# A change to a kernel

A Trainium2 kernel in raw Bass. Each change is traced through the code before it is run; then its result is given, and at the end why.

## The inputs

From the reference program:

~~~python
kernel_name = 'mk_seq_postln_d2_jaxref_r8_2346e7'
~~~

The reference program's inputs, by name, type and shape:

~~~text
L0_attn_x: float32 [4, 512, 128]
L0_attn_A_log: float32 [1, 1, 64]
L0_attn_Dmat: float32 [64, 128]
L0_attn_W_in: float32 [256, 128]
L0_attn_b_in: float32 [256]
L0_attn_W_xp: float32 [64, 128]
L0_attn_b_xp: float32 [64]
L0_attn_W_out: float32 [128, 128]
L0_attn_b_out: float32 [128]
L0_attn_gamma: float32 [128]
L0_attn_beta: float32 [128]
L0_ffn_gate_w: float32 [64, 128]
L0_ffn_gate_bias: float32 [64]
L0_ffn_Wg: float32 [64, 88, 128]
L0_ffn_Wu: float32 [64, 88, 128]
L0_ffn_Wd: float32 [64, 128, 88]
L0_ffn_Sg: float32 [176, 128]
L0_ffn_Su: float32 [176, 128]
L0_ffn_Sd: float32 [128, 176]
L1_attn_Wq: float32 [128, 128]
L1_attn_bq: float32 [128]
L1_attn_Wk: float32 [128, 128]
L1_attn_bk: float32 [128]
L1_attn_Wv: float32 [128, 128]
L1_attn_bv: float32 [128]
L1_attn_Wo: float32 [128, 128]
L1_attn_bo: float32 [128]
L1_ffn_k0: bool [256, 512]
L1_ffn_k1: bool [512, 512]
L1_ffn_k2: bool [512, 128]
L1_ffn_s0: float32 []
L1_ffn_s1: float32 []
L1_ffn_s2: float32 []
~~~

## The kernel

This version passes the check below. Parts that the changes do not touch are left out, as marked.

~~~python
from contextlib import ExitStack
import concourse.bass as bass
from concourse import mybir
P = 128
ALU = mybir.AluOpType
ACT = mybir.ActivationFunctionType
F32 = mybir.dt.float32
BF16 = mybir.dt.bfloat16
U8 = mybir.dt.uint8
U32 = mybir.dt.uint32
I32 = mybir.dt.int32
AX_X = mybir.AxisListType.X
EPS = 1e-5
ROUTED_SCALE = 2.5
HEADS = 16
GROUPS = 8
GROUPS_KEPT = 4
TOP_K = 8
STAGE = 9
def build(nc, x, a_log, dmat, w_in, b_in, w_xp, b_xp, w_out, b_out, gamma, beta,
          gate_w, gate_bias, w_gu, w_d, w_sh, w_shd, w_qkv, b_qk, b_v, w_o, b_o, k0, k1, k2, s012, ident, out):
    B, L, M = x.shape
    T = B * L
    NT = T // P
    TB = L // P
# ... lines 26 to 31 left out
    HT = NT // 2
    BODY = 16
    NBH = -(-(T // 2 * TOP_K + E * (P - 1)) // (P * BODY)) * BODY
    BODIES = NBH // BODY
    NB = 2 * NBH
    NPAIR = NB // 2
    assert NBH <= P
    AHEAD = 8
    HD = M // HEADS
    HG = 4
# ... lines 42 to 47 stand in the diff
    F = k1.shape[0]
    FC = F // P
    with ExitStack() as ctx:
        def sb(name, shape, dt=F32):
            return ctx.enter_context(nc.sbuf_tensor(name, shape, dt))
        def sem(name):
            return ctx.enter_context(nc.semaphore(name))
        xt = sb("xt", [P, NT, M])
        xT = sb("xT", [P, T])
        tmp = sb("tmp", [P, NT, M])
        xb = sb("xb", [P, NT, M])
# ... lines 59 to 67 left out
        idf = sb("idf", [P, P])
# ... lines 69 to 76 left out
        b_qk_s = sb("b_qk_s", [P, 2])
        rows = sb("rows", [P, 3, M])
# ... lines 79 to 89 left out
        before = sb("before", [P, GROUPS, GROUPS])
# ... lines 91 to 94 left out
        tri, onesb = sb("tri", [P, P], BF16), sb("onesb", [P, P], BF16)
# ... lines 96 to 108 left out
        xbT = sb("xbT", [P, 2, 2, P])
        wsh_s = sb("wsh_s", [P, 2 * I2])
        wshd_s = sb("wshd_s", [P, 2, M])
        w_qkv_s = sb("w_qkv_s", [P, 3 * M])
        w_o_s = sb("w_o_s", [P, M])
        kb = sb("kb", [P, 2, F], U8)
        kb1 = sb("kb1", [P, FC, F], U8)
        kb2 = sb("kb2", [P, FC, M], U8)
        s_row = sb("s_row", [P, 3])
# ... lines 118 to 120 left out
        SH = 2 * HEADS
        half = SH * L // 2
        qst = arena[:, 0:half].bitcast(BF16).rearrange("p (h n) -> p h n", h=SH)
        kst = arena[:, half:2 * half].bitcast(BF16).rearrange("p (h n) -> p h n", h=SH)
# ... lines 125 to 128 left out
        gb2 = arena[:, 2 * half:2 * half + 3 * TOP_K * M].rearrange("p (s k m) -> p s k m", k=TOP_K, m=M)
        vt = big[:, 0].rearrange("p (i m c) -> p i m c", i=NGR, m=TB)
# ... lines 131 to 134 left out
        kf = arena[:, 2 * half:2 * half + F + FC * F + FC * M]
        w0 = kf[:, 0:F]
        w1 = kf[:, F:F + FC * F].rearrange("p (c n) -> p c n", c=FC)
        w2 = kf[:, F + FC * F:].rearrange("p (c n) -> p c n", c=FC)
        qf, qr, oT = (t[:].rearrange("p t e -> p (t e)").rearrange("p (o n) -> p o n", o=2) for t in (sc, ra, ch))
        parts = places[:].rearrange("p a n -> p (a n)").rearrange("p (o c n) -> p o c n", o=2, c=NP)
        vs = keep[:].rearrange("p t e -> p (t e)").rearrange("p (k m h c) -> p k m h c", k=2, m=TB, h=HG)
        mx = sb("mx", [P, 2, HG * TB])
        mr = sb("mr", [P, 2, HG * TB])
        mp = sb("mp", [P, 2, P // (HG * TB), HG * TB], BF16)
        zeros = sb("zeros", [P, 4 * M])
        mT = sb("mT", [NP * HG * TB, 2, P], BF16)
# ... lines 147 to 153 stand in the diff
        s_st, s_rstd, s_v, s_p, s_xn = sem("s_st"), sem("s_rstd"), sem("s_v"), sem("s_p"), sem("s_xn")
        s_tr, s_trs = sem("s_tr"), sem("s_trs")
        s_xz, s_xzs, s_u, s_h = sem("s_xz"), sem("s_xzs"), sem("s_u"), sem("s_h")
        s_y, s_ys, s_yo, s_xb = sem("s_y"), sem("s_ys"), sem("s_yo"), sem("s_xb")
        s_lg, s_lgs, s_rw = sem("s_lg"), sem("s_lgs"), sem("s_rw")
        s_zero, s_cum, s_pos, s_idx, s_eid, s_tab = (sem(n) for n in ("s_zero", "s_cum", "s_pos", "s_idx", "s_eid", "s_tab"))
        ld, stq, g_in = ([sem(f"{n}{r}") for r in range(4)] for n in ("ld", "stq", "g_in"))
        s_sc, g2_in = ([sem(f"{n}{r}") for r in range(k)] for n, k in (("s_sc", 2), ("g2_in", 3)))
        rows_back, comb = sem("rows_back"), sem("comb")
# ... lines 163 to 189 stand in the diff
            sp.dma_start(idf[:], ident).then_inc(s_w, 16)
            for q in range(B):
                sp.dma_start(xt[:, TB * q:TB * q + TB, :], x.rearrange(tiled, p=P)[:, TB * q:TB * q + TB, :]).then_inc(s_x, 16)
                sp.wait_ge(s_x, 16 * q + 16)
            for dst, src in ((w_in_s[:], w_in), (w_xp_s[:], w_xp), (dmat_s[0:S], dmat), (dmat_s[S:2 * S], dmat),
                             (w_out_s[:], w_out), (gamma_s[:], gamma), (beta_s[:], beta), (b_in_s[:], b_in),
                             (b_xp_s[0:S], b_xp), (b_xp_s[S:2 * S], b_xp), (decay[0:S], a_log), (decay[S:2 * S], a_log),
                             (gate_s[:], gate_w), (bias_row[:], gate_bias.broadcast_to([P, E])),
                             (rows[:, 0], b_out.broadcast_to([P, M]))):
                sp.dma_start(dst, src).then_inc(s_w, 16)
            sp.wait_ge(s_const, 1)
            for f in range(2):
                sp.dma_start(xd[f].rearrange("(p b c) m -> p b (c m)", p=P, c=4),
                             zeros[:].unsqueeze(1).broadcast_to([P, NBH // 4, 4 * M])).then_inc(s_zero, 16)
# ... lines 204 to 207 left out
            for dst, src in ((rows[:, 1], b_v.broadcast_to([P, M])), (rows[:, 2], b_o.broadcast_to([P, M])),
# ... lines 209 to 211 left out
                sp.dma_start(dst, src).then_inc(s_wa, 16)
            if STAGE >= 2:
# ... lines 214 to 216 left out
                sp.wait_ge(s_sc[0], 16 * HT * TOP_K)
                xq, oq = ([a.rearrange("(q j p) m -> p q j m", j=4, p=P) for a in d] for d in (xd, od))
                QH = NBH // 4
                def quads(q, done, src, dst, store):
                    for r in range(4):
                        if src is not None:
                            sp.wait_ge(xt_ready, done * 2 + (2 * r + 2))
                            sp.dma_start(xin[:, r], src[:, bass.ds(q + r, 1)].rearrange("p a j m -> p (a j) m")).then_inc(ld[r], 16)
                        sp.wait_ge(acc_done, done * 2 + (2 * r + 4))
                        sp.dma_start(dst[:, bass.ds(store + r, 1)].rearrange("p a j m -> p (a j) m"), ob[:, r]).then_inc(stq[r], 16)
                for r in range(4):
                    sp.dma_start(xin[:, r], xq[0][:, r]).then_inc(ld[r], 16)
                with sp.Fori(0, BODIES - 1) as j:
                    q = sp.snap(j * 4)
                    quads(q + 4, q, xq[0], oq[0], q)
                sp.wait_ge(s_sc[1], 16 * HT * TOP_K)
                quads(0, QH - 4, xq[1], oq[0], QH - 4)
                with sp.Fori(0, BODIES - 1) as j:
                    q = sp.snap(j * 4)
# ... lines 236 to 251 stand in the diff
                    for c in range(NP):
                        sp.dma_start(kst[KD + c:KD + c + 1, hd:hd + HG, :].rearrange("p h n -> p (h n)"),
# ... lines 254 to 259 stand in the diff
                        if i == GB * (b - 1) + 1:
                            stacked(sp, b)
            sp.wait_ge(s_out, 1)
            sp.dma_start(out.rearrange(tiled, p=P), xt[:]).then_inc(s_out, 16)
            sp.wait_ge(s_out, 17)
            sp.wait_ge(s_we, 64)
            sp.wait_ge(s_zero, 32)
            sp.wait_ge(s_wa, 16 * 9)
        @block.gpsimd
        def _(pool):
            pn = [0]
            def own(ins):
                pn[0] += 1
                ins.then_inc(s_p, 1)
                pool.wait_ge(s_p, pn[0])
# ... lines 275 to 296 left out
            pool.sem_inc(s_const, 1)
            def rstd_of(k):
                pool.wait_ge(s_st, k + 1)
                q = k % B
                r = rstd[:, TB * q:TB * q + TB]
                own(pool.tensor_scalar(r, mv[:, TB * q:TB * q + TB, 1], EPS, None, ALU.add))
                pool.tensor_tensor(r, r, minus_half[:], ALU.pow).then_inc(s_rstd, 1)
            for q in range(B):
                rstd_of(q)
            pool.wait_ge(s_w, 16 * 16)
            own(pool.tensor_tensor(xb[:], xt[:], xt[:], ALU.add))
            pool.tensor_tensor(xb[:], xb[:], rows[:, 0:1].broadcast_to([P, NT, M]), ALU.add).then_inc(s_xb, 1)
            for q in range(B, 2 * B):
                rstd_of(q)
            if STAGE < 2:
                return
            pool.wait_ge(s_zero, 32)
            for f in range(2):
                pool.wait_ge(s_idx, f + 1)
                pool.wait_ge(s_xn, B + 2 * f + 2)
                for t in range(HT * f, HT * f + HT):
# ... lines 318 to 323 stand in the diff
                                            in_offset=bass.IndirectOffsetOnAxis(ap=idx[:, t, k:k + 1], axis=0)).then_inc(landed, 16)
            for r in range(4):
                pool.wait_ge(stq[r], 16 * BODIES)
            for t in range(HT):
                if t >= 4:
                    pool.wait_ge(comb, TOP_K * (t - 3))
                bring(0, t, gb[:, t % 4], g_in[t % 4])
                pool.wait_ge(g_in[t % 4], 16 * TOP_K * (t // 4 + 1))
                pool.sem_inc(rows_back, 1)
            for q in range(2 * B, 2 * B + 2):
                rstd_of(q)
            for r in range(4):
                pool.wait_ge(stq[r], 32 * BODIES)
# ... lines 337 to 391 stand in the diff
        def _(act):
            act.wait_ge(s_w, 16 * 16)
            act.activation(decay[:], decay[:], ACT.Exp).then_inc(s_decay, 1)
            act.wait_ge(s_decay, 1)
            act.activation(decay[:], decay[:], ACT.Exp, scale=-1.0).then_inc(s_decay, 1)
            act.activation(idb[:], idf[:], ACT.Copy).then_inc(s_idb, 1)
            def turned(k, dst, **how):
                act.wait_ge(s_tr, k + 1)
                act.activation(dst, ps[:, k % B, :], ACT.Identity, **how).then_inc(s_trs, 1)
            for b in range(B):
                turned(b, xT[:, L * b:L * b + L], scale=gamma_s[:], bias=beta_s[:])
            for b in range(B):
                for o, (dst, f) in enumerate(((xpT, ACT.Silu), (zT, ACT.Sigmoid))):
                    act.wait_ge(s_xz, 2 * b + o + 1)
                    act.activation(dst[:, b], ps[:, 4 + (2 * b + o) % 4, :], f, bias=b_in_s[:, o:o + 1]).then_inc(s_xzs, 1)
# ... lines 407 to 414 left out
            for t in range(NT + 2):
# ... lines 416 to 418 left out
                if 1 <= t <= NT:
                    act.wait_ge(th_ready, t)
                    act.activation(hmT[0:KI, (t - 1) % 2], ps[0:KI, 4 + (t - 1) % 2, 0:2 * P].rearrange("p (a i) -> p a i", a=2), ACT.Copy).then_inc(th_copied, 1)
            def act_pair(s, u):
                if not isinstance(s, int) or 1 <= s <= NPAIR:
# ... lines 424 to 426 left out
                if not isinstance(s, int) or 2 <= s <= NPAIR + 1:
                    act.wait_ge(th_ready, s + (NT - 1))
                    act.activation(hmT[0:KI, u % 2], ps[0:KI, 4 + u % 2, 0:2 * P].rearrange("p (a i) -> p a i", a=2), ACT.Copy).then_inc(th_copied, 1)
            for u in range(8):
                act_pair(u, u)
            with act.Fori(1, NB // BODY) as j:
                s0 = act.snap(j * 8)
                for u in range(8):
# ... lines 435 to 452 stand in the diff
                    if h == 0:
                        act.wait_ge(pv_done, TB * i + (mt + 1))
                    act.activation(ering[:, HG * (mt % 2) + h], ps[:, 4 + h % 2, :], ACT.Exp, scale=SCALE).then_inc(exp_ready, 1)
# ... lines 456 to 471 stand in the diff
            act_group(NGR - 2, 0)
            act_group(NGR - 1, 1)
            for b in range(B):
                turned(3 * B + b, xT[:, L * b:L * b + L])
            if STAGE < 4:
                return
            for b in range(B):
                turned(4 * B + b, xT[:, L * b:L * b + L])
            act.wait_ge(s_kf, 1)
            for b in range(B):
                for layer, dst in enumerate((h1, h2)):
                    for c in range(FC):
                        n = (2 * b + layer) * FC + c
                        act.wait_ge(s_f, n + 1)
                        act.activation(dst[:, c], ps[:, c, :], ACT.Relu, scale=s_row[:, layer:layer + 1]).then_inc(s_fs, 1)
        @block.vector
        def _(v):
            vn = [0]
            def own(ins):
                vn[0] += 1
                ins.then_inc(s_v, 1)
                v.wait_ge(s_v, vn[0])
            def stats(src, q):
                for t in range(TB * q, TB * q + TB):
                    ins = v.bn_stats(st[:, t], src[:, t])
                own(ins)
                for t in range(TB * q, TB * q + TB):
                    ins = v.bn_aggr(mv[:, t], st[:, t])
                ins.then_inc(s_st, 1)
            def normalise(dst, src, k):
                q = k % B
                v.wait_ge(s_rstd, k + 1)
                v.wait_ge(s_st, k + 1)
                for t in range(TB * q, TB * q + TB):
                    ins = v.tensor_scalar(dst[:, t], src[:, t], mv[:, t, 0:1], rstd[:, t:t + 1], ALU.subtract, ALU.mult)
                ins.then_inc(s_xn, 1)
            own(v.memset(cnt[:, 0:2], 0.0))
            v.sem_inc(acc_done, 2)
            v.sem_inc(s1_free, 2)
            v.sem_inc(exp_ready, 2)
            v.sem_inc(pv_done, 2)
# ... lines 513 to 613 left out
            if STAGE < 2:
                v.wait_ge(s_xn, 2 * B)
                v.sem_inc(s_out, 1)
                return
            for t in range(NT + 2):
                if t < NT:
                    v.wait_ge(sg_ready, t + 1)
                    v.tensor_tensor(hm[:, t % 2, :, 0:I], sg[:, t % 2], ps[:, 2 + t % 2, I2:2 * I2].rearrange("p (a i) -> p a i", a=2),
                                    ALU.mult).then_inc(hm_ready, 1)
                if t >= 2:
                    v.wait_ge(d_ready, t - 1)
                    v.tensor_tensor(xb[:, t - 2], ps[:, 6 + t % 2, 0:M], xt[:, t - 2], ALU.add).then_inc(s_sh, 1)
# ... lines 626 to 630 left out
            def dve_pair(s, u, earlier=0):
                static = isinstance(s, int)
                if not static or s < NPAIR:
                    v.wait_ge(xt_ready, s + 1)
                    v.tensor_copy(xbT[:, u % 2], ps[:, u % 2, 0:2 * P].rearrange("p (a m) -> p a m", a=2)).then_inc(x_copied, 1)
                if not static or 1 <= s <= NPAIR:
                    v.wait_ge(sg_ready, s + NT)
                    v.tensor_tensor(hm[:, (u - 1) % 2, :, 0:I], sg[:, (u - 1) % 2],
                                    ps[:, 2 + (u - 1) % 2, 0:2 * I2].rearrange("p (a i) -> p a i", a=2)[:, :, I:I2], ALU.mult).then_inc(hm_ready, 1)
                if not static or 3 <= s:
                    quad, part = (u - 3) // 2 % 4, (u - 3) % 2
                    if part == 0 and (not static or s >= 11):
                        v.wait_ge(stq[quad], 16 * ((s - 3) // 8) if static else earlier * 16 + (32 if u >= 3 else 16))
                    v.wait_ge(d_ready, s + (NT - 2))
                    v.tensor_copy(ob[:, quad, 2 * part:2 * part + 2], ps[:, 6 + (u - 3) % 2, 0:2 * M].rearrange("p (a m) -> p a m", a=2)).then_inc(acc_done, 1)
# ... lines 646 to 649 left out
            def add_row(t, k):
                if k >= 1:
                    v.wait_ge(comb, t * TOP_K + k)
                ts = bass.ds(t, 1)
                v.scalar_tensor_tensor(out=tmp[:, ts], in0=gb[:, bass.ds(t % 4, 1), k], scalar=wk[:, ts, k], in1=(tmp if k else xb)[:, ts],
                                       op0=ALU.mult, op1=ALU.add).then_inc(comb, 1)
            with v.Fori(0, BODIES) as j:
                s0 = v.snap(j * 8 + 16)
                for u in range(8):
                    dve_pair(s0 + u, u, j)
            with v.Fori(0, BODIES - 2) as t:
                s0 = v.snap(t * 8 + (8 * BODIES + 16))
                v.wait_ge(rows_back, t + 1)
# ... lines 663 to 670 stand in the diff
                        v.wait_ge(rows_back, t + 1)
# ... lines 672 to 714 stand in the diff
                    v.wait_ge(max_in, 16 * NP * i - 16 * NP)
                v.tensor_copy(mT[:, k], ps[0:NP * HG * TB, 7, 0:P // 2].bitcast(BF16)).then_inc(mT_copied, 1)
            def norm_out(i, k):
                v.wait_ge(o_turn, i + 1)
                turnedv = ps[:, 7].rearrange("p (m h c) -> p m h c", m=TB, h=HG)
                v.reciprocal(rc[:], turnedv[:, :, :, HD]).then_inc(rc_done, 1)
                v.wait_ge(rc_done, i + 1)
# ... lines 722 to 750 stand in the diff
            dve_group(NGR - 2, 0)
            dve_group(NGR - 1, 1)
            norm_out(NGR - 1, 1)
            v.wait_ge(s_xb, 2)
            add_and_norm(3 * B, s_pr, 4, xb)
            if STAGE < 4:
                v.wait_ge(s_xn, 4 * B)
                v.sem_inc(s_out, 1)
                return
            for q in range(B):
                v.wait_ge(s_fo, q + 1)
                own(v.scalar_tensor_tensor(out=tmp[:, TB * q:TB * q + TB], in0=ps[:, 4 + q].rearrange("p (t m) -> p t m", m=M),
                                           scalar=s_row[:, 2:3], in1=xt[:, TB * q:TB * q + TB], op0=ALU.mult, op1=ALU.add))
                stats(tmp, q)
                normalise(xt, tmp, 4 * B + q)
            v.wait_ge(s_xn, 5 * B)
            v.sem_inc(s_out, 1)
        @block.tensor
        def _(pe):
            pe.wait_ge(s_w, 16)
            def turn(k, src):
                if k >= B:
                    pe.wait_ge(s_trs, k - B + 1)
                for t in range(TB):
                    ins = pe.transpose(ps[:, k % B, P * t:P * t + P], src(TB * (k % B) + t), idf[:])
                ins.then_inc(s_tr, 1)
            for b in range(B):
                pe.wait_ge(s_xn, b + 1)
                turn(b, lambda t: tmp[:, t])
            pe.wait_ge(s_w, 16 * 16)
            for b in range(B):
                pe.wait_ge(s_trs, b + 1)
# ... lines 783 to 825 left out
            for t in range(NT + 2):
# ... lines 827 to 833 left out
                if t >= 2:
# ... lines 835 to 839 left out
                    ins.then_inc(d_ready, 1)
            def pe_pair(s, u, expert):
                static = isinstance(s, int)
                if not static or s < NPAIR:
                    quad, part = u // 2, u % 2
                    if part == 0:
                        pe.wait_ge(ld[quad], 16 * (s // 8) + 16 if static else s // 8 * 16 + 16)
# ... lines 847 to 860 left out
                if not static or 3 <= s:
# ... lines 862 to 866 left out
                    ins.then_inc(d_ready, 1)
            def experts_of(first, blocks):
                _, got = nc.values_load_multi_w_load_instructions(
                    tab[0:1, bass.ds(first + (AHEAD + blocks[0]), len(blocks))], engines=[mybir.EngineType.PE],
# ... lines 871 to 875 left out
            for u in range(8):
                pe_pair(u, u, chosen)
            with pe.Fori(1, NB // BODY) as j:
                chosen = experts_of(j * BODY, range(-6, 14))
                s0 = pe.snap(j * 8)
                for u in range(8):
                    pe_pair(s0 + u, u, chosen)
# ... lines 883 to 908 stand in the diff
                return bass.ds(i % (2 * GB) * HG + h, 1)
            def flat(ap):
                return ap.rearrange("p a n -> p (a n)")
            def max_scores(i, h, c):
                if c % 2 == 0:
                    pe.wait_ge(s1_free, 2 * HG * i + (2 * h + c // 2 + 1))
                ins = pe.matmul(ps[:, c, :], flat(kst[0:KD, head(i, h), P * c:P * c + P]), flat(qst[0:KD, head(i, h), :]),
                                start=True, stop=True)
                if c % 2:
                    ins.then_inc(s1_ready, 1)
            def scores(i, mt, h):
                if mt == 0 and h == 0:
                    pe.wait_ge(max_in, 16 * NP * i + 16 * NP)
                pe.wait_ge(exp_ready, HG * TB * i + (HG * mt + h + 1))
                pe.matmul(ps[:, 4 + h % 2, :], flat(qst[0:KS, head(i, h), P * mt:P * mt + P]), flat(kst[0:KS, head(i, h), :]),
                          start=True, stop=True).then_inc(s2_ready, 1)
            def values(i, k, mt):
                if mt == 0:
                    pe.wait_ge(vs_ready, i + 1)
                    if not isinstance(i, int) or i >= 1:
                        pe.wait_ge(o_evac, i)
                pe.wait_ge(exp_ready, HG * TB * i + (HG * (mt + 1) + 2))
# ... lines 931 to 933 left out
                ins.then_inc(pv_done, 1)
            def turn_max(i, k):
                pe.wait_ge(split_done, i + 1)
                if not isinstance(i, int) or i >= 3:
                    pe.wait_ge(o_norm, i - 2)
                pe.transpose(ps[:, 7, 0:P // 2].bitcast(BF16), mp[:, k].rearrange("p c n -> p (c n)"), idb[:]).then_inc(mT_ready, 1)
            def turn_out(i, k):
                pe.wait_ge(o_evac, i + 1)
                if not isinstance(i, int) or i + 2 < NGR:
                    pe.wait_ge(mT_copied, i + 3)
                else:
                    pe.wait_ge(o_norm, i)
                for c in range(TB):
                    ins = pe.transpose(ps[:, 7, P * c:P * c + P], oT[:, k, P * c:P * c + P], idf[:])
                ins.then_inc(o_turn, 1)
            def pe_group(i, k):
# ... lines 950 to 976 stand in the diff
            turn_max(0, 0)
            for h in range(HG):
                for c in range(TB):
# ... lines 980 to 988 stand in the diff
            pe_group(NGR - 2, 0)
            pe_group(NGR - 1, 1)
            turn_out(NGR - 2, 0)
            turn_out(NGR - 1, 1)
            for b in range(B):
                pe.wait_ge(o_norm, GB * (b + 1))
                turn(3 * B + b, lambda t: ot[:, t])
            for b in range(B):
                pe.wait_ge(s_trs, 3 * B + b + 1)
                for t in range(TB):
                    ins = pe.matmul(ps[:, 4 + b, P * t:P * t + P], xT[:, L * b + P * t:L * b + P * t + P], w_o_s[:], start=True, stop=True)
# ... lines 1000 to 1002 left out
            for b in range(B):
                pe.wait_ge(s_xn, 3 * B + b + 1)
# ... lines 1005 to 1007 left out
            pe.wait_ge(s_kf, 1)
            pe.wait_ge(s_trs, 5 * B)
# ... lines 1010 to 1058 left out
~~~

## The check

Each version is built for the chip and then run in the instruction-level simulator with its race detector on. The run must end, and the outputs must be finite and agree with the reference within bounds. A version can fail by a data race, a semaphore race, a deadlock, NaN or inf, wrong values, a read of memory that it has not written, or a refusal by the build. The simulator fills memory that was never written with NaN and refuses most reads of bytes that still belong to an earlier tile.

## Change 1, to the kernel above

~~~diff
--- before.py
+++ after.py
@@ -42,6 +42,9 @@
     GB = HEADS // HG
     NGR = B * GB
     SCALE = float(M) ** -0.5
+    TURN_AFTER = {2: 2, 4: 3}
+    QKV_AFTER = {2: 3, 3: 5}
+    HEAD_GROUPS = 6
     NP = 3
     KD = 96
     KS = KD + NP
@@ -147,7 +150,7 @@
         rc = sb("rc", [P, TB, HG])
         ps = ctx.enter_context(nc.psum_tensor("ps", [P, 8, 512], F32))
         xd, od = ([nc.dram_tensor(f"{n}{f}", (NBH * P, M), F32, kind="Internal").ap() for f in range(2)] for n in ("xd", "od"))
-        scr = nc.dram_tensor("scr", (2, NP, P, B, L), BF16, kind="Internal").ap()
+        scr = nc.dram_tensor("scr", (2, B, HEADS, NP, HD, L), BF16, kind="Internal").ap()
         s_x = sem("s_x")
         s_w, s_we, s_wa, s_wf = sem("s_w"), sem("s_we"), sem("s_wa"), sem("s_wf")
         s_idb, s_const, s_decay = sem("s_idb"), sem("s_const"), sem("s_decay")
@@ -163,27 +166,35 @@
         xt_ready, x_copied, s_sh = sem("xt_ready"), sem("x_copied"), sem("s_sh")
         gu_ready, sg_ready, hm_ready = sem("gu_ready"), sem("sg_ready"), sem("hm_ready")
         th_ready, th_copied, d_ready, acc_done = sem("th_ready"), sem("th_copied"), sem("d_ready"), sem("acc_done")
-        s_qk, s_qks, s_part, s_pw, s_stk = sem("s_qk"), sem("s_qks"), sem("s_part"), sem("s_pw"), sem("s_stk")
+        s_qk, s_qks, s_part, s_pw = sem("s_qk"), sem("s_qks"), sem("s_part"), sem("s_pw")
+        s_stk = [sem(f"s_stk{b}") for b in range(B)]
         s_pad, s_vv, s_vvs = sem("s_pad"), sem("s_vv"), sem("s_vvs")
         stack_ready = sem("stack_ready")
         s1_ready, s1_free, split_done = sem("s1_ready"), sem("s1_free"), sem("split_done")
         mT_ready, mT_copied, max_in = sem("mT_ready"), sem("mT_copied"), sem("max_in")
         s2_ready, exp_ready, pv_done = sem("s2_ready"), sem("exp_ready"), sem("pv_done")
         vs_ready, o_evac, o_turn, o_norm = sem("vs_ready"), sem("o_evac"), sem("o_turn"), sem("o_norm")
-        rc_done = sem("rc_done")
+        rc_done, s_vs = sem("rc_done"), sem("s_vs")
         s_pr, s_kf, s_f, s_fs, s_out, s_r = sem("s_pr"), sem("s_kf"), sem("s_f"), sem("s_fs"), sem("s_out"), sem("s_r")
         s_fo = sem("s_fo")
         block = ctx.enter_context(nc.Block())
         tiled = "b (t p) m -> p (b t) m"
         NDR, NDQ = NP * NP * 2, NP
+        STK = NP + NP * NP
+        def write_parts(sp, b):
+            for o in range(2):
+                sp.wait_ge(s_part, 2 * b + o + 1)
+                for c in range(NP):
+                    sp.dma_start(scr[o, b, :, c], parts[:, o, c]).then_inc(s_pw, 16)
+                sp.wait_ge(s_pw, 16 * NP * (2 * b + o + 1))
         def load_stack(sp, b):
-            for o, stack in enumerate((qst, kst)):
-                for j in range(NP * NP):
-                    part = (j % NP, j // NP)[o]
-                    sp.dma_start(stack[HD * j:HD * j + HD, HEADS * (b % 2):HEADS * (b % 2) + HEADS, :],
-                                 scr[o, part, :, b, :].rearrange("(h d) n -> d h n", d=HD)).then_inc(s_stk, 16)
+            hs = slice(HEADS * (b % 2), HEADS * (b % 2) + HEADS)
+            for c in range(NP):
+                sp.dma_start(qst[NP * HD * c:NP * HD * (c + 1), hs, :], scr[0, b].rearrange("h c d n -> (c d) h n")).then_inc(s_stk[b], 16)
+            for j in range(NP * NP):
+                sp.dma_start(kst[HD * j:HD * j + HD, hs, :], scr[1, b, :, j // NP].rearrange("h d n -> d h n")).then_inc(s_stk[b], 16)
         def stacked(sp, b):
-            sp.wait_ge(s_stk, 16 * 2 * NP * NP * (b + 1))
+            sp.wait_ge(s_stk[b], 16 * STK)
             sp.sem_inc(stack_ready, 1)
         @block.sync
         def _(sp):
@@ -236,16 +247,19 @@
                     quads(q + 4, q + QH, xq[1], oq[1], q)
                 quads(0, 2 * QH - 4, None, oq[1], QH - 4)
             if STAGE >= 3:
-                for b in range(B):
-                    for o in range(2):
-                        sp.wait_ge(s_part, 2 * b + o + 1)
-                        sp.dma_start(scr[o, :, :, b, :].rearrange("c p n -> p c n"), parts[:, o]).then_inc(s_pw, 16)
-                        sp.wait_ge(s_pw, 16 * (2 * b + o + 1))
-                    if b < 2:
-                        if b == 0:
-                            sp.wait_ge(s_pad, 1)
-                        load_stack(sp, b)
-                        stacked(sp, b)
+                write_parts(sp, 0)
+                sp.wait_ge(d_ready, NT + NPAIR)
+                load_stack(sp, 0)
+                for stack in (qst, kst):
+                    sp.dma_start(stack[NP * NP * HD:KD].rearrange("p (a h) n -> p a (h n)", h=2),
+                                 zeros[NP * NP * HD:KD].bitcast(BF16).unsqueeze(1).broadcast_to([KD - NP * NP * HD, SH // 2, 2 * L])).then_inc(s_pad, 16)
+                sp.dma_start(qst[KD:KS].rearrange("p h (a n) -> p (h a) n", n=P),
+                             onesb[KD:KS].unsqueeze(1).broadcast_to([NP, SH * L // P, P])).then_inc(s_pad, 16)
+                write_parts(sp, 1)
+                sp.wait_ge(s_pad, 48)
+                stacked(sp, 0)
+                load_stack(sp, 1)
+                stacked(sp, 1)
                 for i in range(NGR):
                     sp.wait_ge(mT_copied, i + 1)
                     hd = HG * (i % (2 * GB))
@@ -254,6 +268,8 @@
                                      mT[HG * TB * c:HG * TB * c + HG * TB, i % 2, :]).then_inc(max_in, 16)
                     sp.wait_ge(max_in, 16 * NP * (i + 1))
                     for b in range(2, B):
+                        if i == QKV_AFTER[b] + 1:
+                            write_parts(sp, b)
                         if i == GB * (b - 1):
                             sp.wait_ge(s2_ready, HG * TB * i)
                             load_stack(sp, b)
@@ -318,6 +334,9 @@
                     for k in range(TOP_K):
                         pool.indirect_dma_start(out=xd[f], out_offset=bass.IndirectOffsetOnAxis(ap=idx[:, t, k:k + 1], axis=0),
                                                 in_=xt[:, t], in_offset=None).then_inc(s_sc[f], 16)
+            own(pool.memset(vs, 0.0))
+            own(pool.memset(vs[:, :, :, :, HD:HD + 1], 1.0))
+            pool.sem_inc(s_vs, 1)
             def bring(f, t, slot, landed):
                 for k in range(TOP_K):
                     pool.indirect_dma_start(out=slot[:, k], out_offset=None, in_=od[f],
@@ -337,55 +356,22 @@
             for t in range(HT):
                 if t >= 3:
                     pool.wait_ge(comb, TOP_K * (HT + t - 2))
-                bring(1, HT + t, gb2[:, t % 3], g2_in[t % 3])
-            for q in range(2 * B + 2, 3 * B):
-                rstd_of(q)
+                bring(1, t, gb2[:, t % 3], g2_in[t % 3])
+                if t == TB:
+                    rstd_of(2 * B + 2)
+            rstd_of(2 * B + 3)
             if STAGE >= 3:
+                pool.wait_ge(s_wa, 16 * 9)
+                pool.wait_ge(comb, TOP_K * NT)
+                lower = xbT[:].rearrange("p u a m -> p (u a m)")
+                own(pool.tensor_scalar(w0, kb[:, 0], 2.0, None, ALU.mult))
+                own(pool.tensor_scalar(lower, kb[:, 1], 2.0, None, ALU.mult))
+                own(pool.tensor_tensor(w0, w0, lower, ALU.subtract))
+                own(pool.tensor_scalar(w1, kb1[:], 2.0, -1.0, ALU.mult, ALU.add))
+                own(pool.tensor_scalar(w2, kb2[:], 2.0, -1.0, ALU.mult, ALU.add))
+                pool.tensor_scalar(s_row[:, 0:2], s_row[:, 0:2], 2.0, None, ALU.mult).then_inc(s_kf, 1)
                 pool.wait_ge(s_xn, 3 * B)
-                pool.wait_ge(s_wa, 16 * 9)
-                own(pool.memset(qst[64:P], 0.0))
-                own(pool.memset(kst[64:P], 0.0))
-                own(pool.memset(qst[KD:P], 1.0))
-                pool.sem_inc(s_pad, 1)
-                own(pool.memset(vs[:], 0.0))
-                own(pool.memset(vs[:, :, :, :, HD:HD + 1], 1.0))
-                own(pool.tensor_tensor(xb[:], xt[:], rows[:, 2:3].broadcast_to([P, NT, M]), ALU.add))
-                pool.sem_inc(s_xb, 1)
-                def stage_values(i, k):
-                    pool.wait_ge(pv_done, TB * i + 2 - TB) if not (isinstance(i, int) and i < 2) else None
-                    pool.tensor_tensor(vs[:, k, :, :, 0:HD], vt[:, bass.ds(i, 1)].rearrange("p a m (h d) -> p (a m) h d", h=HG),
-                                       zeros[:, 0:TB * HG * HD].rearrange("p (m h d) -> p m h d", m=TB, h=HG), ALU.add).then_inc(vs_ready, 1)
-                def split_max(i, k):
-                    pool.wait_ge(s1_free, 2 * HG * i + (2 * HG + 2))
-                    if not (isinstance(i, int) and i < 2):
-                        pool.wait_ge(mT_ready, i - 1)
-                    nm, r = mx[:, k], mr[:, k]
-                    pool.tensor_tensor(r, zeros[:, 0:HG * TB], nm, ALU.subtract).then_inc(s_r, 1)
-                    pool.wait_ge(s_r, 5 * i + 1)
-                    pool.tensor_tensor(mp[:, k, 0], r, zeros[:, 0:HG * TB], ALU.add).then_inc(s_r, 1)
-                    pool.wait_ge(s_r, 5 * i + 2)
-                    pool.tensor_tensor(r, r, mp[:, k, 0], ALU.subtract).then_inc(s_r, 1)
-                    pool.wait_ge(s_r, 5 * i + 3)
-                    pool.tensor_tensor(mp[:, k, 1], r, zeros[:, 0:HG * TB], ALU.add).then_inc(s_r, 1)
-                    pool.wait_ge(s_r, 5 * i + 4)
-                    pool.tensor_tensor(r, r, mp[:, k, 1], ALU.subtract).then_inc(s_r, 1)
-                    pool.wait_ge(s_r, 5 * i + 5)
-                    pool.tensor_tensor(mp[:, k, 2], r, zeros[:, 0:HG * TB], ALU.add).then_inc(split_done, 1)
-                pool.wait_ge(s_vvs, B)
-                stage_values(0, 0)
-                split_max(0, 0)
-                def pool_group(i, k):
-                    if not isinstance(i, int) or i + 1 < NGR:
-                        split_max(i + 1, 1 - k)
-                        stage_values(i + 1, 1 - k)
-                pool_group(0, 0)
-                pool_group(1, 1)
-                with pool.Fori(1, NGR // 2 - 1) as j:
-                    i = pool.snap(j * 2)
-                    pool_group(i, 0)
-                    pool_group(i + 1, 1)
-                pool_group(NGR - 2, 0)
-                pool_group(NGR - 1, 1)
+                pool.tensor_tensor(xb[:], xt[:], rows[:, 2:3].broadcast_to([P, NT, M]), ALU.add).then_inc(s_xb, 1)
                 for q in range(3 * B, (5 if STAGE > 3 else 4) * B):
                     rstd_of(q)
         @block.scalar
@@ -435,18 +421,28 @@
                     act_pair(s0 + u, u)
             for u in range(3):
                 act_pair(NPAIR + u, u)
-            for b in range(B):
-                turned(2 * B + b, xT[:, L * b:L * b + L])
             if STAGE < 3:
+                for b in range(B):
+                    turned(2 * B + b, xT[:, L * b:L * b + L])
                 return
-            for b in range(B):
+            def turn_in(b, bank):
+                act.wait_ge(s_tr, 2 * B + b + 1)
+                act.activation(xT[:, L * b:L * b + L], ps[:, bank, :], ACT.Identity).then_inc(s_trs, 1)
+            def qk_in(b, bank):
                 for o in range(2):
                     act.wait_ge(s_qk, 2 * b + o + 1)
                     if b >= 1:
                         act.wait_ge(s_part, 2 * (b - 1) + o + 1)
-                        act.wait_ge(s_pw, 16 * (2 * (b - 1) + o + 1))
-                    act.activation(parts[:, o, 0], ps[:, 4 + o, :], ACT.Identity, bias=b_qk_s[:, o:o + 1])
-                    act.activation(qf[:, o], ps[:, 4 + o, :], ACT.Identity, bias=b_qk_s[:, o:o + 1]).then_inc(s_qks, 1)
+                        act.wait_ge(s_pw, 16 * NP * (2 * (b - 1) + o + 1))
+                    act.activation(parts[:, o, 0], ps[:, bank + o, :], ACT.Identity, bias=b_qk_s[:, o:o + 1])
+                    act.activation(qf[:, o], ps[:, bank + o, :], ACT.Identity, bias=b_qk_s[:, o:o + 1]).then_inc(s_qks, 1)
+            act.wait_ge(s_wa, 16 * 9)
+            for b in range(2):
+                turn_in(b, b)
+                qk_in(b, 4)
+            def stage_values(i, k):
+                act.activation(vs[:, k, :, :, 0:HD], vt[:, bass.ds(i, 1)].rearrange("p a m (h d) -> p (a m) h d", h=HG),
+                               ACT.Copy).then_inc(vs_ready, 1)
             def exps(i, mt):
                 for h in range(HG):
                     act.wait_ge(s2_ready, HG * TB * i + (HG * mt + h + 1))
@@ -456,16 +452,28 @@
             def act_group(i, k):
                 for mt in range(1, TB):
                     exps(i, mt)
+                    if mt == 1 and (not isinstance(i, int) or i + 1 < NGR):
+                        stage_values(i + 1, 1 - k)
                 if not isinstance(i, int) or i + 1 < NGR:
                     exps(i + 1, 0)
                 act.wait_ge(pv_done, TB * i + (TB + 2))
                 if not isinstance(i, int) or i >= 2:
                     act.wait_ge(o_turn, i - 1)
                 act.activation(oT[:, k], ps[:, 6, :], ACT.Copy).then_inc(o_evac, 1)
+            act.wait_ge(s_vs, 1)
+            act.wait_ge(s_vvs, 2)
+            stage_values(0, 0)
             exps(0, 0)
-            act_group(0, 0)
-            act_group(1, 1)
-            with act.Fori(1, NGR // 2 - 1) as j:
+            for i in range(HEAD_GROUPS):
+                act_group(i, i % 2)
+                if i in TURN_AFTER:
+                    turn_in(TURN_AFTER[i], 3)
+                for b in range(2, B):
+                    if i == QKV_AFTER[b]:
+                        qk_in(b, 0)
+                if i + 1 == QKV_AFTER[B - 1] + 1:
+                    act.wait_ge(s_vvs, B)
+            with act.Fori(HEAD_GROUPS // 2, NGR // 2 - 1) as j:
                 i = act.snap(j * 2)
                 act_group(i, 0)
                 act_group(i + 1, 1)
@@ -663,8 +671,10 @@
                 for u in range(8):
                     dve_pair(s0 + u, u, t + BODIES)
                     add_row(t, u)
+            stats(tmp, 0)
             for u in range(3):
                 dve_pair(NPAIR + u, u)
+            normalise(xt, tmp, 2 * B)
             for k in range(TOP_K):
                 for t in range(HT - 2, HT):
                     if k == 0:
@@ -672,43 +682,50 @@
                     v.scalar_tensor_tensor(out=tmp[:, t], in0=gb[:, t % 4, k], scalar=wk[:, t, k:k + 1], in1=(tmp if k else xb)[:, t],
                                            op0=ALU.mult, op1=ALU.add).then_inc(comb, 1)
                 v.wait_ge(comb, TOP_K * (HT - 2) + 2 * k + 2)
-            for q in range(2):
-                stats(tmp, q)
-            for q in range(2):
-                normalise(xt, tmp, 2 * B + q)
-            for t in range(HT):
+            stats(tmp, 1)
+            def combine(t):
                 v.wait_ge(g2_in[t % 3], 16 * TOP_K * (t // 3 + 1))
                 for k in range(TOP_K):
                     v.scalar_tensor_tensor(out=tmp[:, HT + t], in0=gb2[:, t % 3, k], scalar=wk[:, HT + t, k:k + 1],
                                            in1=(tmp if k else xb)[:, HT + t], op0=ALU.mult, op1=ALU.add).then_inc(comb, 1)
                     v.wait_ge(comb, TOP_K * (HT + t) + k + 1)
-            for q in range(2, B):
-                stats(tmp, q)
-            for q in range(2, B):
-                normalise(xt, tmp, 2 * B + q)
-            if STAGE < 3:
-                v.wait_ge(s_xn, 3 * B)
-                v.sem_inc(s_out, 1)
-                return
-            v.wait_ge(s_wa, 16 * 9)
-            for b in range(B):
-                v.wait_ge(s_vv, b + 1)
-                v.tensor_tensor(vt[:, GB * b:GB * b + GB].rearrange("p g m c -> p m g c"),
-                                ps[:, 6].rearrange("p (m g c) -> p m g c", m=TB, g=GB),
-                                rows[:, 1:2].rearrange("p a (g c) -> p a g c", g=GB).broadcast_to([P, TB, GB, HG * HD]),
-                                ALU.add).then_inc(s_vvs, 1)
+            def qk_parts(b):
                 for o in range(2):
                     v.wait_ge(s_qks, 2 * b + o + 1)
                     own(v.tensor_tensor(qr[:, o], qf[:, o], parts[:, o, 0], ALU.subtract))
                     own(v.tensor_copy(parts[:, o, 1], qr[:, o]))
                     v.tensor_tensor(parts[:, o, 2], qr[:, o], parts[:, o, 1], ALU.subtract).then_inc(s_part, 1)
-            def row_max(i, k, h):
-                if h == 0 and not (isinstance(i, int) and i < 2):
-                    v.wait_ge(split_done, i - 1)
-                for a in range(2):
-                    v.wait_ge(s1_ready, 2 * HG * i + (2 * h + a + 1))
-                    v.tensor_reduce(mx[:, k, TB * h + 2 * a:TB * h + 2 * a + 2], ps[:, 2 * a:2 * a + 2, :], AX_X,
-                                    ALU.max).then_inc(s1_free, 1)
+            def v_in(b, bank):
+                v.wait_ge(s_vv, b + 1)
+                v.tensor_tensor(vt[:, GB * b:GB * b + GB].rearrange("p g m c -> p m g c"),
+                                ps[:, bank].rearrange("p (m g c) -> p m g c", m=TB, g=GB),
+                                rows[:, 1:2].rearrange("p a (g c) -> p a g c", g=GB).broadcast_to([P, TB, GB, HG * HD]),
+                                ALU.add).then_inc(s_vvs, 1)
+            if STAGE < 3:
+                normalise(xt, tmp, 2 * B + 1)
+                for t in range(HT):
+                    combine(t)
+                for q in range(2, B):
+                    stats(tmp, q)
+                for q in range(2, B):
+                    normalise(xt, tmp, 2 * B + q)
+                v.wait_ge(s_xn, 3 * B)
+                v.sem_inc(s_out, 1)
+                return
+            v.wait_ge(s_wa, 16 * 9)
+            qk_parts(0)
+            normalise(xt, tmp, 2 * B + 1)
+            v_in(0, 6)
+            qk_parts(1)
+            v_in(1, 6)
+            for t in range(2):
+                combine(t)
+            for r in range(4):
+                v.wait_ge(stq[r], 32 * BODIES)
+            def row_max(i, k, h, a):
+                v.wait_ge(s1_ready, 2 * HG * i + (2 * h + a + 1))
+                v.tensor_reduce(mx[:, k, TB * h + 2 * a:TB * h + 2 * a + 2], ps[:, 2 * a:2 * a + 2, :], AX_X,
+                                ALU.max).then_inc(s1_free, 1)
             def copy_max(i, k):
                 v.wait_ge(mT_ready, i + 1)
                 if not (isinstance(i, int) and i < 2):
@@ -722,29 +739,69 @@
                 dst = otg[:, bass.ds(i // GB, 1), :, bass.ds(i % GB, 1), :].rearrange("p b m g (h c) -> p (b m) (g h) c", h=HG)
                 v.tensor_tensor(dst, turnedv[:, :, :, 0:HD], rc[:].unsqueeze(3).broadcast_to([P, TB, HG, HD]),
                                 ALU.mult).then_inc(o_norm, 1)
-            own(v.tensor_tensor(w0, kb[:, 0], kb[:, 1], ALU.subtract))
-            v.tensor_scalar(w0, w0, 2.0, None, ALU.mult)
-            v.tensor_scalar(w1, kb1[:], 2.0, -1.0, ALU.mult, ALU.add)
-            v.tensor_scalar(w2, kb2[:], 2.0, -1.0, ALU.mult, ALU.add)
-            v.tensor_scalar(s_row[:, 0:2], s_row[:, 0:2], 2.0, None, ALU.mult).then_inc(s_kf, 1)
+            def split_max(i, k, step):
+                nm, r = mx[:, k], mr[:, k]
+                if step == 0:
+                    v.wait_ge(s1_free, 2 * HG * i + (2 * HG + 2))
+                    if not (isinstance(i, int) and i < 2):
+                        v.wait_ge(mT_ready, i - 1)
+                    v.scalar_tensor_tensor(out=mp[:, k, 0], in0=nm, scalar=-1.0, in1=zeros[:, 0:HG * TB], op0=ALU.mult, op1=ALU.add).then_inc(s_r, 1)
+                elif step == 1:
+                    v.wait_ge(s_r, 3 * i + 1)
+                    v.scalar_tensor_tensor(out=r, in0=nm, scalar=-1.0, in1=mp[:, k, 0], op0=ALU.mult, op1=ALU.subtract).then_inc(s_r, 1)
+                elif step == 2:
+                    v.wait_ge(s_r, 3 * i + 2)
+                    v.tensor_copy(mp[:, k, 1], r).then_inc(s_r, 1)
+                else:
+                    v.wait_ge(s_r, 3 * i + 3)
+                    v.tensor_tensor(mp[:, k, 2], r, mp[:, k, 1], ALU.subtract).then_inc(split_done, 1)
             def dve_group(i, k):
                 ahead = not isinstance(i, int) or i + 2 < NGR
                 after = not isinstance(i, int) or i + 1 < NGR
                 for h in range(HG):
-                    if ahead:
-                        row_max(i + 2, k, h)
-                    if h == 0 and after:
-                        copy_max(i + 1, 1 - k)
+                    for a in range(2):
+                        if ahead:
+                            if h == 0 and a == 0:
+                                v.wait_ge(split_done, i + 1)
+                            row_max(i + 2, k, h, a)
+                        if after and h < 2:
+                            split_max(i + 1, 1 - k, 2 * h + a)
+                        if after and h == 2 and a == 0:
+                            copy_max(i + 1, 1 - k)
                 if not isinstance(i, int) or i >= 1:
                     norm_out(i - 1, 1 - k)
             for h in range(HG):
-                row_max(0, 0, h)
-            copy_max(0, 0)
+                for a in range(2):
+                    row_max(0, 0, h, a)
+            for step in range(4):
+                split_max(0, 0, step)
             for h in range(HG):
-                row_max(1, 1, h)
-            dve_group(0, 0)
-            dve_group(1, 1)
-            with v.Fori(1, NGR // 2 - 1) as j:
+                for a in range(2):
+                    row_max(1, 1, h, a)
+                if h == 0:
+                    copy_max(0, 0)
+            for i in range(HEAD_GROUPS):
+                dve_group(i, i % 2)
+                if i == 0:
+                    combine(2)
+                    combine(3)
+                    stats(tmp, 2)
+                elif i == 1:
+                    normalise(xt, tmp, 2 * B + 2)
+                    combine(4)
+                elif i == 2:
+                    combine(5)
+                    combine(6)
+                elif i == 3:
+                    combine(7)
+                    stats(tmp, 3)
+                elif i == 4:
+                    normalise(xt, tmp, 2 * B + 3)
+                for b in range(2, B):
+                    if i == QKV_AFTER[b]:
+                        qk_parts(b)
+                        v_in(b, 2)
+            with v.Fori(HEAD_GROUPS // 2, NGR // 2 - 1) as j:
                 i = v.snap(j * 2)
                 dve_group(i, 0)
                 dve_group(i + 1, 1)
@@ -883,26 +940,33 @@
             chosen = experts_of(NB, range(-6, 0))
             for u in range(3):
                 pe_pair(NPAIR + u, u, chosen)
-            for b in range(B):
-                pe.wait_ge(s_xn, 2 * B + b + 1)
-                turn(2 * B + b, lambda t: xt[:, t])
             if STAGE < 3:
+                for b in range(B):
+                    pe.wait_ge(s_xn, 2 * B + b + 1)
+                    turn(2 * B + b, lambda t: xt[:, t])
                 return
             pe.wait_ge(s_wa, 16 * 9)
             pe.wait_ge(s_idb, 1)
-            for b in range(B):
+            def turn_in(b, bank):
+                pe.wait_ge(s_xn, 2 * B + b + 1)
+                for t in range(TB):
+                    ins = pe.transpose(ps[:, bank, P * t:P * t + P], xt[:, TB * b + t], idf[:])
+                ins.then_inc(s_tr, 1)
+            def qkv_in(b, bank_q, bank_v):
                 pe.wait_ge(s_trs, 2 * B + b + 1)
+                if b >= 1:
+                    pe.wait_ge(s_qks, 2 * b)
+                    pe.wait_ge(s_vvs, b)
                 for o in range(2):
-                    if b >= 1:
-                        pe.wait_ge(s_qks, 2 * (b - 1) + o + 1)
-                    pe.matmul(ps[:, 4 + o, :], w_qkv_s[:, M * o:M * o + M], xT[:, L * b:L * b + L],
+                    pe.matmul(ps[:, bank_q + o, :], w_qkv_s[:, M * o:M * o + M], xT[:, L * b:L * b + L],
                               start=True, stop=True).then_inc(s_qk, 1)
-                if b >= 1:
-                    pe.wait_ge(s_vvs, b)
                 for t in range(TB):
-                    ins = pe.matmul(ps[:, 6, P * t:P * t + P], xT[:, L * b + P * t:L * b + P * t + P], w_qkv_s[:, 2 * M:3 * M],
+                    ins = pe.matmul(ps[:, bank_v, P * t:P * t + P], xT[:, L * b + P * t:L * b + P * t + P], w_qkv_s[:, 2 * M:3 * M],
                                     start=True, stop=True)
                 ins.then_inc(s_vv, 1)
+            for b in range(2):
+                turn_in(b, b)
+                qkv_in(b, 4, 6)
             def head(i, h):
                 if isinstance(i, int):
                     return slice(HG * (i % (2 * GB)) + h, HG * (i % (2 * GB)) + h + 1)
@@ -950,27 +1014,33 @@
                 static = isinstance(i, int)
                 ahead, after = not static or i + 2 < NGR, not static or i + 1 < NGR
                 if ahead:
-                    if static:
-                        pe.wait_ge(stack_ready, (i + 2) // GB + 1)
-                    else:
-                        pe.wait_ge(stack_ready, (i + 2) // GB + 1)
+                    pe.wait_ge(stack_ready, (i + 2) // GB + 1)
                 for mt in range(TB):
                     if mt == TB - 1 and after and (not static or i >= 1):
                         turn_out(i - 1, 1 - k)
                     for h in range(HG):
                         if h == HG - 1:
                             values(i, k, mt)
-                            if mt == 0 and after:
+                            if mt == 1 and after:
                                 turn_max(i + 1, 1 - k)
                         if mt < TB - 1:
                             scores(i, mt + 1, h)
                         elif after:
                             scores(i + 1, 0, h)
                         if ahead:
+                            if mt == 0 and h == 0 and static:
+                                borrowed(i)
                             max_scores(i + 2, mt, h)
+            def borrowed(i):
+                if i - 1 in TURN_AFTER:
+                    pe.wait_ge(s_trs, 2 * B + TURN_AFTER[i - 1] + 1)
+                for b in range(2, B):
+                    if i - 1 == QKV_AFTER[b]:
+                        pe.wait_ge(s_qks, 2 * b + 2)
+                        pe.wait_ge(s_vvs, b + 1)
             pe.wait_ge(stack_ready, 1)
-            pe.wait_ge(s_qks, 2 * B)
-            pe.wait_ge(s_vvs, B)
+            pe.wait_ge(s_qks, 4)
+            pe.wait_ge(s_vvs, 2)
             for h in range(HG):
                 for c in range(TB):
                     max_scores(0, h, c)
@@ -980,9 +1050,17 @@
                     max_scores(1, h, c)
             for h in range(HG):
                 scores(0, 0, h)
-            pe_group(0, 0)
-            pe_group(1, 1)
-            with pe.Fori(1, NGR // 2 - 1) as j:
+            for i in range(HEAD_GROUPS):
+                pe_group(i, i % 2)
+                turns, makes = i in TURN_AFTER, [b for b in range(2, B) if i == QKV_AFTER[b]]
+                if turns or makes:
+                    pe.wait_ge(s1_free, 2 * HG * (i + 3) + 2)
+                if turns:
+                    turn_in(TURN_AFTER[i], 3)
+                for b in makes:
+                    qkv_in(b, 0, 2)
+            borrowed(HEAD_GROUPS)
+            with pe.Fori(HEAD_GROUPS // 2, NGR // 2 - 1) as j:
                 i = pe.snap(j * 2)
                 pe_group(i, 0)
                 pe_group(i + 1, 1)
~~~

### Trace

1. Hunks in order.
 - Constants: `TURN_AFTER`, `QKV_AFTER`, `HEAD_GROUPS = 6`.
 - DRAM `scr` is reshaped to (2, B, HEADS, NP, HD, L).
 - Semaphores: `s_stk` per b, new `s_vs`; `write_parts`, `load_stack` and `stacked` are rewritten.
 - SP: pads of `qst`/`kst` by DMA (`s_pad` 48), and parts written inside the group loop.
 - Pool: early memset of `vs`; `bring(1, HT + t, ...)` becomes `bring(1, t, ...)`; the kf unpack moves here; `stage_values` and `split_max` leave Pool.
 - ACT: `turn_in`, `qk_in`, `stage_values`, six unrolled groups.
 - DVE: statistics and combines interleaved with groups; `row_max` per `a`; `split_max` in four steps; `copy_max` moved to h == 2.
 - PE: `turn_in`, `qkv_in`, `borrowed`, `turn_max` moved from mt 0 to mt 1, six unrolled groups.

2. `scr` and the stacks. Widths: `HD = M // HEADS` gives HD = 8 when M is 128, so NP·NP·HD = 72. The old qst block j held part j % 3; the new block c of 24 rows holds "(c d)", which is parts 0, 1, 2 in order. The old kst block j held part j // 3, and the new one reads `scr[1, b, :, j // NP]`. Three plus nine DMAs meet `STK` = 12, so 16·12 is the full count on a semaphore of its own. The layout is equivalent.

3. Pads. `zeros[72:96].bitcast(BF16)` has 4·128·2 = 1024 columns, repeated 16 times: 16384 = 32 heads × 512. The ones cover qst rows 96..98, repeated 128 × 128 = 16384. The wait for 48 is the full total of three DMAs. kst rows 96..98 come from the `max_in` DMAs. No unwritten row below KS is left for `scores`.

4. Are the second-half gathers still indexed properly? Scatter uses `idx[:, t]` for t in HT·f..HT·f+HT-1 into `xd[f]`. Now `bring(1, t, gb2[:, t % 3], g2_in[t % 3])` runs with t = 0..7, and `bring` uses `ap=idx[:, t, k:k + 1]` on `od[1]`. `combine(t)` multiplies by `wk[:, HT + t]` into `tmp[:, HT + t]`. At t = 0, slots of token tile 0 in half 0 fetch rows of half 1's output for token tile 8. The indices are in range of an equal-sized tensor, so the data is finite but belongs to other tokens. This is a value fault for half the tokens, if the run gets to the comparison.

5. Combine order with HT = 8. Pool at t = 3 waits comb ≥ 8·9 = 72, at t = 4 ≥ 80. DVE does combine(0), (1) before the groups, giving 80. Pool then waits in `rstd_of(2B+2)` for `stats(tmp, 2)`, which follows combine(2), (3) after group 0; those gathers were issued earlier. Combines 5, 6, 7 release one another in the same manner. This part does not cycle by itself.

6. Borrowed banks. After group i, PE waits `s1_free` ≥ 8(i+3)+2, which with the initial 2 means every row maximum through group i+2 has been read. Banks 0 to 3 are then free for the transpose or QKV. `borrowed(i+1)` waits `s_trs`, `s_qks`, `s_vvs` before the first new `max_scores`. For i = 5, `borrowed(HEAD_GROUPS)` stands before the loop. Those banks are closed.

7. `split_max` arithmetic. p0 = bf16(-nm); r = -nm - p0; p1 = bf16(r); p2 = r - p1. Waits on `s_r` are 3i+1, 3i+2, 3i+3, and three increments come per group. `mx` is refilled only after `split_done` ≥ i+1. The values hold.

8. `turn_max` against `split_max`: can PE pass the new position? In `pe_group(0, 0)` the inner body is, in order: at h == 3 `values`, then `if mt == 1 and after: turn_max(i + 1, 1 - k)`, then `scores`, then `max_scores(i + 2, mt, h)`. `turn_max(1, 1)` executes `pe.wait_ge(split_done, 2)`.

9. Who brings `split_done` to 2? Pool's increments are gone; only DVE's step 3 increments it. The prologue `split_max(0, 0, step)` gives 1. The next is in `dve_group(0, 0)`, where `split_max(i + 1, 1 - k, 2 * h + a)` reaches step 3 at h = 1, a = 1. In that iteration `row_max(2, 0, 1, 1)` is issued first.

10. What does that `row_max` wait for? `s1_ready` ≥ 2·4·2 + (2·1 + 1 + 1) = 20. `max_scores` increments on odd c. Groups 0 and 1 give 16; in `pe_group(0)` mt = 0 gives c = 1 and c = 3, so 18; mt = 1 gives c = 1, so 19. The twentieth is `max_scores(2, 1, 3)`, at mt = 1, h = 3, and it stands after `turn_max` in the same iteration.

11. Does anything break this? PE stands at `split_done` ≥ 2 with `s1_ready` at 19. DVE stands at `s1_ready` ≥ 20 with `split_done` at 1. The printed prefills on DVE are `acc_done`, `s1_free`, `exp_ready` and `pv_done`, none of them these two, and the wait counts of the unchanged `max_scores` fit a zero start. The Trainium skill's tensor engine page allows only LDWEIGHTS to be pulled ahead; MATMULs stay in program order, so the blocked one cannot overtake the wait. VectorE is strict FIFO by the same page. The old code had Pool doing the split, so DVE's row maxima did not sit in front of it.

12. Can the engines reach this point? Prologue: `row_max(0)` is fed by 16 matmuls; `split_max(0)` gives 1, so `turn_max(0)` passes; `row_max(1)` and `copy_max(0)` follow. `scores(0, 0, h)` need `max_in`, supplied by SP after `mT_copied` 1. `values(0, 0, 0)` needs `exp_ready` 6, from exps of group 0, and `vs_ready` 1 from ACT. Nothing printed blocks the way before group 0, mt = 1, h = 3.

13. Weighing. The circular wait of steps 8 to 11 occurs in the first attention group on every schedule, so the run does not end. The wrong gather of step 4 is also certain, but would show only in a comparison after the end. The forecast is a hang between PE and DVE.

Verdict before the run: it deadlocks (chance of passing: 3 in 100).

### Result

The version deadlocked.

~~~text
DeadlockException: Deadlock detected!
simulate(): machine quiescent with 55 timeline(s) still parked — deadlock:
  core 0 I-1307: parked on SemWait { wait: SyncWait { sync_type: semaphore, id: 108, ant_name: Some("s_st"), wait_mode: sem_ge_imm, wait_value: Some(11), wait_reg: None }, receive_overhead_ns: 35 }
  core 0 I-1685: parked on SemWait { wait: SyncWait { sync_type: semaphore, id: 179, ant_name: Some("s2_ready"), wait_mode: sem_ge_imm, wait_value: Some(12), wait_reg: None }, receive_overhead_ns: 8 }
  core 0 I-3375: parked on SemWait { wait: SyncWait { sync_type: semaphore, id: 173, ant_name: Some("s1_ready"), wait_mode: sem_ge_imm, wait_value: Some(20), wait_reg: None }, receive_overhead_ns: 7 }
[cut]
~~~

## Trying a fix

Steps 8 to 11 found the fault: I-3375 parked on `s1_ready` 20 is their `row_max`, and I-1685 on `s2_ready` 12 is starved behind `turn_max`. The message is cut. With DVE's order kept, `turn_max` must follow the twentieth increment; step 4's gather index needs `HT + t` again.

~~~diff
--- before.py
+++ after.py
@@ -357,5 +357,5 @@
                 if t >= 3:
                     pool.wait_ge(comb, TOP_K * (HT + t - 2))
-                bring(1, t, gb2[:, t % 3], g2_in[t % 3])
+                bring(1, HT + t, gb2[:, t % 3], g2_in[t % 3])
                 if t == TB:
                     rstd_of(2 * B + 2)
@@ -1022,5 +1022,5 @@
                         if h == HG - 1:
                             values(i, k, mt)
-                            if mt == 1 and after:
+                            if mt == 2 and after:
                                 turn_max(i + 1, 1 - k)
                         if mt < TB - 1:
~~~

At mt = 2 the matmul that raises `s1_ready` to 20 already stands in front of `turn_max`, so the last split step can run. `copy_max` still gets its transpose before `turn_out` at mt = 3 needs `mT_copied`, so no new circle arises. The restored index matches `wk` and `tmp`. What remains is a race on aliased buffers whose lines are left out, such as `keep` or `big`, which the hang may have hidden; a pass is the likelier end. Chance of passing: 83 in 100.

The patched version passed the check.

The pass bears out the cure of the cycle: `turn_max` now follows `max_scores(2, 1, 3)`, and no race on aliased buffers was found. It gives up the position at mt = 1. By the same count, placing `turn_max` behind `max_scores` in the mt = 1 body should serve too, but that was not run. The index hunk was not run alone, so its need is not proven by a run; the patched version was not run on a chip.

## Why change 1 failed

A wait must not stand, on an in-order queue, in front of the instruction that its own producer needs. The rule comes from the code's waits and the Trainium skill's tensor engine page: VectorE is strict FIFO and MATMULs stay in program order. Before the change the split ran on Pool, behind row maxima up to its own group only, so no row maximum of the next group stood in front of it. A chip would hang too.

The trace in hindsight. The forecast was right, and steps 8 to 11 decided it. Step 5's claim that combines 5, 6 and 7 release one another is wrong in its detail: the gathers of tiles 5, 6 and 7 wait on combines 2, 3 and 4 (`comb` 88, 96 and 104), not on one another, which still makes no cycle. Step 11's remark on `max_scores` proves nothing, since its waits are on `s1_free`, which starts at 2. Step 11 assumed a zero start for `s1_ready` and `split_done` although part of the DVE code is left out; the deadlock bears out the count. Step 12's claim that nothing blocks earlier is settled by where ACT was parked, on a score issued just after the blocked `turn_max`. The second fault of step 4, `bring(1, t, ...)`, was not run to a comparison; the patched version restores `bring(1, HT + t, ...)`.

To carry over. When work moves from one engine's queue into another's, or a consumer's wait moves, list what now stands in front of the producer on its in-order queue, and check that none of it needs, directly or through another engine, something the consumer's engine issues after that wait.
